# A change to a kernel

A Trainium2 kernel in raw Bass. Each change is traced through the code before it is run; then its result is given, and at the end why.

## The inputs

From the reference program:

~~~python
kernel_name = 'mk_metaformer_d1_conv_nchw256_r4_01f3b1'
~~~

The reference program's inputs, by name, type and shape:

~~~text
x: float32 [8, 64, 32, 32]
L0_conv_Wqkv: float32 [192, 64]
L0_conv_bqkv: float32 [192]
L0_conv_Wout: float32 [64, 64]
L0_conv_bout: float32 [64]
L0_ffn_Wr: float32 [64, 8]
L0_ffn_br: float32 [8]
L0_ffn_W1: float32 [8, 64, 128]
L0_ffn_b1: float32 [8, 128]
L0_ffn_W2: float32 [8, 128, 64]
L0_ffn_b2: float32 [8, 64]
L0_ffn_gamma: float32 [64]
L0_ffn_beta: float32 [64]
~~~

## The kernel

This version passes the check below. Parts that the changes do not touch are left out, as marked.

~~~python
from contextlib import ExitStack
import concourse.bass as bass
from concourse import mybir
from concourse.alu_op_type import AluOpType as ALU
F32 = mybir.dt.float32
F16 = mybir.dt.float16
BF16 = mybir.dt.bfloat16
U32 = mybir.dt.uint32
ACT = mybir.ActivationFunctionType
AX_X = mybir.AxisListType.X
P = 128
B, C, N = 8, 64, 1024
NP = B // 2
CH = N // P
G2 = 2 * CH
HALF = N // 2
HEADS = 8
D = C // HEADS
E, F = 8, 128
TOP = 2
# ... lines 21 to 29 left out
def offsets(cols):
    at, out = 0, {}
# ... lines 32 to 38 left out
def build_program(nc, x_tok, x_cha, small, w12, consts, constb, out):
    with ExitStack() as ctx:
        def sb(name, shape, dt=F32):
            return ctx.enter_context(nc.sbuf_tensor(name, shape, dt))
        def sem(name):
            return ctx.enter_context(nc.semaphore(name))
# ... lines 45 to 50 left out
        T = sb("T", [P, NP, N])
# ... lines 52 to 55 left out
        HI = sb("HI", [P, NP, N], F16)
        LO = sb("LO", [P, NP, N], F16)
        ST = sb("ST", [P, B, N], F16)
        H = sb("H", [P, 2, 2, N])
# ... lines 60 to 64 left out
        w1hl = sb("w1hl", [P, E, 2, F], F16)
        w2c = sb("w2c", [P, E * C])
        b2c = sb("b2c", [P, E])
        bst = sb("bst", [P, NP, CH, 6])
        v1 = sb("v1", [P, NP * G2])
        rt1 = sb("rt1", [P, NP, G2])
# ... lines 71 to 81 left out
        cbs = sb("cbs", [P, B])
        RW = sb("RW", [P, 2, HALF])
        bst2 = sb("bst2", [P, NP, CH, 6])
        v2 = sb("v2", [P, NP * G2])
        nwt = sb("nwt", [P, 3, NP * G2])
        r2 = sb("r2", [P, NP, G2])
        v3 = sb("v3", [P, NP, G2])
        r3 = sb("r3", [P, NP, G2])
        rd = sb("rd", [P, 2, G2])
# ... lines 91 to 97 stand in the diff
        rx = sb("rx", [P, 2, (E + 1) * B])
        rsm = sb("rsm", [P, 8, B])
        m8 = sb("m8", [P, B, 8])
        i8 = sb("i8", [P, B, 8], U32)
        wk = sb("wk", [P, B, TOP])
        w1g = sb("w1g", [P, 2, TOP, 2, 2, F], F16)
        w2g = sb("w2g", [P, 2, 2, TOP, C])
        iota = sb("iota", [P, E])
        i8f = sb("i8f", [P, TOP, B])
        hot = sb("hot", [P, TOP, B * E])
        hb = sb("hb", [P, 3, B * E])
        b1s = sb("b1s", [P, TOP, B])
        wz = sb("wz", [P, HALF], BF16)
# ... lines 111 to 115 left out
        def cf(name, p0=0, p1=P):
            a, b = OFF_C[name]
            return cst[p0:p1, a:b]
# ... lines 119 to 124 left out
            return ap.rearrange("p (q h b) -> p h q b", h=2, b=2)
        WQ, WK = slice(0, C), slice(C, 2 * C)
        pA = ctx.enter_context(nc.psum_tensor("pA", [P, N], F32))
        pB = ctx.enter_context(nc.psum_tensor("pB", [P, N], F32))
        pC = ctx.enter_context(nc.psum_tensor("pC", [P, N], F32))
# ... lines 130 to 136 stand in the diff
        def pair_view(ap):
            return ap.rearrange("p (l c) -> p l c", l=2)
        ps_g = [q[:, 0:2 * G1] for q in small_bank]
        ps_p1 = [pair_view(q[:, 260:388]) for q in small_bank]
        ps_vb = [pair_view(q[:, 0:128]) for q in small_bank]
        ps_s = [pair_view(q[:, 128:256]) for q in small_bank]
        ps_aw = pB[:, 0:HALF]
# ... lines 144 to 153 stand in the diff
        s_x = [sem(f"s_x{p}") for p in range(NP)]
        s_ut = [sem(f"s_ut{p}") for p in range(NP)]
        s_fin = [sem(f"s_fin{i}") for i in range(2 * NP)]
# ... lines 157 to 164 stand in the diff
        def split3(engine, link, b, n, src, done):
            to = slice(b, b + n)
            link(engine.tensor_copy(R3[:, to, 0, :], src))
            engine.tensor_tensor(rd[:, to, :], src, R3[:, to, 0, :], ALU.subtract)
            link(engine.tensor_tensor(R3[:, to, 1, :], src, R3[:, to, 0, :], ALU.subtract))
            engine.tensor_tensor(R3[:, to, 2, :], rd[:, to, :], R3[:, to, 1, :], ALU.subtract).then_inc(done, 1)
        def add_residual(engine, queue, p, h):
            queue.wait_ge(s["vv"], 2 * p + h + 1)
            queue.wait_ge(s["tbeta"], p + 1)
            cols = slice(h * HALF, (h + 1) * HALF)
            engine.tensor_tensor(OUT[:, p, cols], V[:, p, cols], T[:, p, cols], ALU.add).then_inc(s_fin[2 * p + h], 1)
        @block.sync
        def _(sp):
# ... lines 178 to 186 left out
            for p in range(NP):
                for half, src, done in ((0, HI, s["hi"]), (1, LO, s["lo"])):
                    sp.wait_ge(done, 2 * p + 2)
                    for h in range(2):
                        sp.dma_start(ST[half * C:(half + 1) * C, 2 * p:2 * p + 2, h * HALF:(h + 1) * HALF],
                                     src[h * C:(h + 1) * C, p, :].rearrange("c (b n) -> c b n", b=2)
                                     ).then_inc(s_st[p], 16)
# ... lines 194 to 202 left out
        def _(act):
            for p in range(2):
                act.dma_start(XT[:, p, HALF:N], x_tok[:, p, HALF:N]).then_inc(s_xh[p][1], 16)
# ... lines 206 to 208 left out
            for p in range(NP):
                for b in range(2):
                    act.dma_start(X[C:P, p, b * HALF:(b + 1) * HALF],
                                  x_cha[b * C:(b + 1) * C, p, HALF:N]).then_inc(s_x[p], 16)
            def evac_gram(g):
                act.wait_ge(s["gram"], g + 1)
                nc.scalar.copy(Gs[:, g, :], ps_g[g]).then_inc(s["gs"], 1)
            def evac_u(p):
                act.wait_ge(s["tb"], p + 1)
                nc.scalar.copy(U[:, p, :], ut[:, :]).then_inc(s["u"], 1)
# ... lines 219 to 224 left out
            def evac_b1(g):
                act.wait_ge(s["b1"], g + 1)
                nc.scalar.copy(B1s[:, g, :, :], ps_b1[g]).then_inc(s["b1s"], 1)
            def evac_mt(g):
                act.wait_ge(s["mt"], g + 1)
                nc.scalar.copy(MTs[:, 2 * g:2 * g + 2, :], ps_mt[g]).then_inc(s["mts"], 1)
            def split_w1(h):
                act.wait_ge(s["w1p"], h + 1)
                src = ps_w1[h].rearrange("p (e f) -> p e f", f=F)
# ... lines 234 to 239 stand in the diff
                nc.scalar.copy(HI[:, p, cols], UF[:, p, cols]).then_inc(s["hi"], 1)
            def add_beta(p):
                nc.scalar.activation(T[:, p, :], T[:, p, :], ACT.Identity, bias=w("beta")).then_inc(s["tbeta"], 1)
            act.wait_ge(s["wcp"], 1)
            nc.scalar.mul(wTc[:, WQ], ps_aw[:, 0:C], D ** -0.5)
            nc.scalar.copy(wTc[:, C:3 * C], ps_aw[:, C:3 * C])
            nc.scalar.mul(bqs[:, :], w("bq"), D ** -0.5)
            nc.scalar.copy(b2c[:, :], ps_aw[:, 260:260 + E])
            act.wait_ge(s["wrz"], 1)
            for h in range(2):
                nc.scalar.copy(wrbd[h * C:(h + 1) * C, h * E:(h + 1) * E],
                               ps_aw[h * C:(h + 1) * C, 3 * C:3 * C + E]).then_inc(s["wrd"], 1)
            nc.scalar.copy(wvc[:, :], ps_aw[:, 300:300 + C]).then_inc(s["wcv"], 1)
            act.wait_ge(s["bvz"], 1)
            act.wait_ge(s_wsm, 16)
            for b in range(2):
                nc.scalar.copy(bvbd[b * C:(b + 1) * C, b:b + 1], w("bv", b * C, (b + 1) * C)).then_inc(s["bvd"], 1)
# ... lines 257 to 262 left out
            evac_gram(1)
            evac_u(3)
            evac_b1(0)
            evac_mt(0)
            softmax_exp(1)
# ... lines 268 to 285 stand in the diff
            def half_tanh():
# ... lines 287 to 295 stand in the diff
                act.wait_ge(s["b1d"], k + 1)
                return b1s[:, k, 2 * p + b:2 * p + b + 1]
            def gelu(p, k, b):
                step = TOP * p + k
                bias = gelu_bias(p, k, b)
                act.wait_ge(s["mm1"], 2 * step + b + 1)
                if step >= 2:
                    act.wait_ge(s["mm2"], step - 1)
                nc.scalar.activation(H[:, step % 2, b, :], h_ps[b][:, :], ACT.Gelu, bias=bias,
                                     scale=1.0 / (S_U * S_W)).then_inc(s["gelu"], 1)
            def square_z(p):
                act.wait_ge(s["mm2"], TOP * (p + 1))
# ... lines 308 to 310 left out
                for n, b in enumerate((1, 0)):
                    if n:
                        act.wait_ge(s["zs"], 2 * p + 1)
                    cols = slice(b * HALF, (b + 1) * HALF)
                    nc.scalar.activation(SQ[:, p % 2, cols], y_ps[:, cols], ACT.Square,
                                         bias=c2[:, 2 * p + b:2 * p + b + 1]).then_inc(s["sq3"], 1)
            def evac_rows3(p):
# ... lines 318 to 320 left out
                nc.scalar.copy(RW[:, p % 2, 0:HALF // 2], pM[:, 0:HALF // 2]).then_inc(s["rw3"], 1)
            for step in range(TOP * NP):
                p, k = step // TOP, step % TOP
                if k == 1 and p >= 1:
                    square_z(p - 1)
                gelu(p, k, 0)
# ... lines 327 to 345 left out
        def _(pool):
# ... lines 347 to 351 left out
            nc.gpsimd.memset(wz[:, :], 1.0).then_inc(s["wz"], 1)
            nc.gpsimd.memset(UT[:, :, :, 0:P + 2:P + 1], 1.0).then_inc(s["ones"], 1)
            nc.gpsimd.memset(bvbd[:, :], 0.0).then_inc(s["bvz"], 1)
            def low(p, b):
                pool.wait_ge(s["hi"], 2 * p + b + 1)
                cols = slice(b * HALF, (b + 1) * HALF)
                nc.gpsimd.tensor_tensor(LO[:, p, cols], UF[:, p, cols], HI[:, p, cols],
                                        ALU.subtract).then_inc(s["lo"], 1)
            def low_w1(h):
                pool.wait_ge(s["w1f"], h + 1)
                e = slice(h * E // 2, (h + 1) * E // 2)
                nc.gpsimd.tensor_tensor(w1hl[:, e, 1, :],
                                        w1f[:, h * HALF:(h + 1) * HALF].rearrange("p (e f) -> p e f", f=F),
                                        w1hl[:, e, 0, :], ALU.subtract).then_inc(s["w1l"], 1)
            def load_expert(p, k, b):
                return nc.gpsimd.value_load(i8[0:1, 2 * p + b, k:k + 1], min_val=0, max_val=E - 1)
            def gather_w1(p, k, b, expert):
                if p >= 2:
                    pool.wait_ge(s["mm1"], 2 * TOP * (p - 1))
                nc.gpsimd.tensor_copy(w1g[:, p % 2, k, b, :, :], w1hl[:, bass.ds(expert, 1), :, :]).then_inc(s["w1g"], 1)
            def load_experts(p):
                pool.wait_ge(s["top"], 2)
                experts = [[load_expert(p, k, b) for b in range(2)] for k in range(TOP)]
                for k in range(TOP):
                    for b in range(2):
                        gather_w1(p, k, b, experts[k][b])
                return experts
            def gather_w2(p, experts):
                if p >= 2:
                    pool.wait_ge(s["mm2"], TOP * (p - 1))
                for k in range(TOP):
                    for b in range(2):
                        nc.gpsimd.tensor_tensor(w2g[:, p % 2, b, k, :], w2c[:, bass.ds(experts[k][b] * C, C)],
                                                wk[:, 2 * p + b, k:k + 1].broadcast_to([P, C]),
                                                ALU.mult).then_inc(s["g2"], 1)
            nc.gpsimd.memset(wrbd[:, :], 0.0).then_inc(s["wrz"], 1)
            nc.gpsimd.memset(brz[:, :], 0.0).then_inc(s["brzz"], 1)
            nc.gpsimd.memset(ones_m[:, :], 1.0 / (S_U * N)).then_inc(s["onesm"], 1)
# ... lines 390 to 393 left out
            nc.gpsimd.tensor_copy(brz[:, :].rearrange("p (b k e) -> p b k e", b=4, e=E)[:, :, 0, :],
                                  w("br").unsqueeze(1).broadcast_to([P, 4, E])).then_inc(s["brz"], 1)
            low_w1(0)
            low_w1(1)
            low(0, 0)
            low(0, 1)
            pool.wait_ge(s["top"], 1)
            pool.wait_ge(s["w1h"], 2)
# ... lines 402 to 411 stand in the diff
            low(1, 1)
            gather_w2(1, load_experts(1))
            for p in range(2, NP):
                low(p, 0)
# ... lines 416 to 431 left out
        def _(dve):
            count = [0]
            def link(ins, between=None):
                count[0] += 1
                ins.then_inc(s["dve"], 1)
                if between:
                    between()
                dve.wait_ge(s["dve"], count[0])
            def rsqrt(v, m, out, done, between=None, at=0):
                y, t, q = (nwt[:, i, at:at + m] for i in range(3))
                link(nc.vector.tensor_scalar(y.bitcast(U32), v.bitcast(U32), -0.5, float(0x5F3759DF), ALU.mult,
                                             ALU.add), between)
                link(nc.vector.tensor_tensor(t, y, y, ALU.mult), between)
# ... lines 445 to 451 left out
                nc.vector.scalar_tensor_tensor(out=out, in0=t, scalar=RS_A3, in1=y, op0=ALU.add,
                                               op1=ALU.mult).then_inc(done, 1)
            def token_stats(p, j):
                if p < 2 and j % (CH // 2) == 0:
                    dve.wait_ge(s_xh[p][j // (CH // 2)], 16)
# ... lines 457 to 461 left out
            def rstd1(p, n, between=None):
                cols = slice(p * G2, (p + n) * G2)
# ... lines 464 to 466 left out
            def scale1(p):
                dve.wait_ge(s["pow1"], max(p, 1))
                for j0 in (0, CH // 2):
                    j1 = j0 + CH // 2
                    nc.vector.tensor_tensor(
# ... lines 472 to 474 left out
                        .broadcast_to([P, CH // 2, 2, C]), ALU.mult).then_inc(s_ut[p], 1)
            def att_p1(g):
# ... lines 477 to 485 left out
                link(nc.vector.scalar_tensor_tensor(out=vbs[:, g, 1, :, :], in0=vbs[:, g, 0, :, :],
                                                    scalar=bqs[:, 0:1],
                                                    in1=cf("mask").unsqueeze(1).broadcast_to([P, 2, C]),
                                                    op0=ALU.mult, op1=ALU.add))
            def att_scores(g):
                dve.wait_ge(s["s_ps"], g + 1)
                link(nc.vector.tensor_tensor(sm[:, g, :, :], vbs[:, g, 1, :, :], ps_s[g], ALU.add))
                nc.vector.tensor_reduce(nmx[:, g, :], sm[:, g, :, :], AX_X, ALU.max, negate=True).then_inc(s["sms"], 1)
            def att_probs(g):
                dve.wait_ge(s["exs"], g + 1)
                link(nc.vector.reciprocal(ssum[:, g, 1, :], ssum[:, g, 0, :]))
                nc.vector.tensor_tensor(A[:, g, :, :], Ex[:, g, :, :],
                                        ssum[:, g, 1, :].unsqueeze(2).broadcast_to([P, 2, C]),
                                        ALU.mult).then_inc(s["a_sb"], 1)
            def att_bias(g):
                dve.wait_ge(s["mts"], g + 1)
                nc.vector.tensor_tensor(cbs[:, 4 * g:4 * g + 4], w("bout").broadcast_to([P, 4]), ps_cb[g],
                                        ALU.add).then_inc(s["cbs"], 1)
            def residual1(p, batches=(0, 1)):
                dve.wait_ge(s["cbs"], p // 2 + 1)
                dve.wait_ge(s_x[p], 64)
                for b in batches:
                    cols, i = slice(b * HALF, (b + 1) * HALF), 2 * p + b
                    dve.wait_ge(s["conv"], i + 1)
                    nc.vector.scalar_tensor_tensor(out=T[:, p, cols], in0=cv[:, cols], scalar=cbs[:, i:i + 1],
                                                   in1=X[:, p, cols], op0=ALU.add, op1=ALU.add).then_inc(s["t"], 1)
            def turned_stats(p, b):
                dve.wait_ge(s["tt"], 2 * p + b + 1)
                for j in range(b * CH // 2, (b + 1) * CH // 2):
                    last = nc.vector.bn_stats(bst2[:, p, j, :],
                                              tt[:, j * P:(j + 1) * P].rearrange("p (h c) -> p c h", h=2))
                last.then_inc(s["bt"], 1)
            def rstd2():
                dve.wait_ge(s["bt"], 2 * NP)
                dve.wait_ge(s["pow1"], NP - 1)
                link(nc.vector.tensor_scalar(v2[:, :].rearrange("p (k h) -> p k h", h=2), square_sums(bst2, 0, NP),
# ... lines 522 to 534 stand in the diff
                                            ps_lg[g][:, 0:2 * P].rearrange("p (b k e) -> p b e k", b=4, e=E),
                                            AX_X)
            def normal2(p, b):
                i = 2 * p + b
                dve.wait_ge(s["rb"], i + 1)
                cols = slice(b * HALF, (b + 1) * HALF)
                nc.vector.tensor_tensor(UF[:, p, cols], T[:, p, cols], rb[p][b], ALU.mult).then_inc(s["uf"], 1)
            for p in range(2):
                for j in range(CH):
# ... lines 544 to 548 left out
            for j in range(CH):
# ... lines 550 to 552 left out
            def stats_between():
                if seen[0] < CH:
# ... lines 555 to 558 left out
            while seen[0] < CH:
# ... lines 560 to 571 left out
            att_bias(0)
            att_scores(1)
            residual1(0)
            att_probs(1)
            residual1(1)
# ... lines 577 to 586 stand in the diff
            rstd2()
            weigh_scores(0)
            weigh_scores(1)
            normal2(0, 0)
            read_logits(0).then_inc(s["lr"], 1)
            link(read_logits(1))
            dve.wait_ge(s["lr"], 1)
            def be(ap):
                return ap.rearrange("p (b e) -> p b e", e=E)
            def over_e(ap):
                return ap.unsqueeze(2).broadcast_to([P, B, E])
            link(nc.vector.tensor_reduce(rsm[:, 0, :], be(rout[:, 0, :]), AX_X, ALU.max))
            nc.vector.tensor_tensor(be(rout[:, 1, :]), be(rout[:, 0, :]), over_e(rsm[:, 0, :]),
                                    ALU.subtract).then_inc(s["rx1"], 1)
            normal2(0, 1)
            dve.wait_ge(s["rexp1"], 1)
            link(nc.vector.reduce_sum(rsm[:, 1, :], be(rout[:, 2, :]), AX_X))
            link(nc.vector.reciprocal(rsm[:, 2, :], rsm[:, 1, :]))
            link(nc.vector.tensor_tensor(be(rout[:, 0, :]), be(rout[:, 2, :]), over_e(rsm[:, 2, :]), ALU.mult))
            link(nc.vector.reduce_sum(rsm[:, 3, :], rout[:, 0, :].rearrange("p (b e) -> p e b", e=E), AX_X))
            link(nc.vector.reciprocal(rsm[:, 4, :], rsm[:, 3, :]))
            link(nc.vector.tensor_scalar(rsm[:, 5, :], rsm[:, 4, :], CAPACITY / N, 1.0, ALU.mult, ALU.min))
            link(nc.vector.tensor_tensor(be(rout[:, 3, :]), be(rout[:, 0, :]),
                                         rsm[:, 5, :].unsqueeze(1).broadcast_to([P, B, E]), ALU.mult))
            def largest(i):
                return nc.vector.max(m8[:, i, :], rout[:, 3, i * E:(i + 1) * E])
            def indices(i):
                return nc.vector.max_index(i8[:, i, :], m8[:, i, :], rout[:, 3, i * E:(i + 1) * E])
# ... lines 615 to 617 left out
            indices(1).then_inc(s["top"], 1)
# ... lines 619 to 622 left out
            nc.vector.tensor_tensor(be(rx[:, 0, 0:B * E]), be(rout[:, 3, :]),
                                    m8[:, :, 0:1].broadcast_to([P, B, E]), ALU.subtract).then_inc(s["rx2"], 1)
            normal2(1, 0)
            dve.wait_ge(s["rexp2"], 1)
            link(nc.vector.tensor_scalar(rx[:, 0, :], rx[:, 1, :], -1.0, 1.0, ALU.mult, ALU.add))
            link(nc.vector.reciprocal(rx[:, 1, :], rx[:, 0, :]))
            link(nc.vector.reduce_sum(rsm[:, 0, :], be(rx[:, 1, 0:B * E]), AX_X))
            link(nc.vector.tensor_scalar(rsm[:, 1, :], rsm[:, 0, :], E / 2.0, None, ALU.subtract))
# ... lines 631 to 643 stand in the diff
            dve.wait_ge(s["top"], 2)
            dve.wait_ge(s["iota"], E)
            for k in range(TOP):
                last = nc.vector.tensor_copy(i8f[:, k, :], i8[:, :, k])
            link(last)
            for k in range(TOP):
                last = nc.vector.tensor_tensor(be(hot[:, k, :]), iota[:, :].unsqueeze(1).broadcast_to([P, B, E]),
                                               over_e(i8f[:, k, :]), ALU.is_equal)
            link(last)
            for k in range(TOP):
                last = nc.vector.tensor_tensor(be(hb[:, k, :]), be(hot[:, k, :]),
                                               w("b1T").unsqueeze(1).broadcast_to([P, B, E]), ALU.mult)
            link(last)
            for k in range(TOP):
                nc.vector.reduce_sum(b1s[:, k, :], be(hb[:, k, :]), AX_X).then_inc(s["b1d"], 1)
            dve.wait_ge(s["wkd"], 1)
            dve.wait_ge(s["b1d"], TOP)
            for k in range(TOP):
                last = nc.vector.tensor_tensor(be(hb[:, k, :]), be(hot[:, k, :]), over_e(wk[:, :, k]), ALU.mult)
            link(last)
            link(nc.vector.tensor_tensor(hb[:, 2, :], hb[:, 0, :], hb[:, 1, :], ALU.add))
            link(nc.vector.tensor_tensor(be(hb[:, 0, :]), be(hb[:, 2, :]),
                                         b2c[:, :].unsqueeze(1).broadcast_to([P, B, E]), ALU.mult))
            nc.vector.reduce_sum(c2[:, :], be(hb[:, 0, :]), AX_X).then_inc(s["c2d"], 1)
            dve.wait_ge(s["c2d"], 1)
            def evac_z(p):
                dve.wait_ge(s["mm2"], TOP * (p + 1))
                for b in range(2):
                    if b:
                        dve.wait_ge(s["sq3"], 2 * p + 1)
                    cols, i = slice(b * HALF, (b + 1) * HALF), 2 * p + b
                    nc.vector.tensor_scalar(ZS[:, p, cols], y_ps[:, cols], c2[:, i:i + 1], w("gamma"),
                                            ALU.add, ALU.mult).then_inc(s["zs"], 1)
            def rstd3(p):
                dve.wait_ge(s["mom3"], p + 1)
                pm = moments_of(pM)
                nc.vector.tensor_scalar(by_half(v3[:, p, :]), pm[:, 0], RSQRT, RSQRT * EPS_T, ALU.mult,
                                        ALU.add).then_inc(s["red3"], 1)
                dve.wait_ge(s["red3"], p + 1)
                if p == 0:
                    dve.wait_ge(s["pow2"], 1)
# ... lines 685 to 692 left out
            def scale_z(p, h):
                dve.wait_ge(s["rb3"], 2 * p + h + 1)
                cols = slice(h * HALF, (h + 1) * HALF)
                nc.vector.tensor_tensor(V[:, p, cols], ZS[:, p, cols], rb3[p][h], ALU.mult).then_inc(s["vv"], 1)
# ... lines 697 to 717 left out
        def _(pe):
            mm = nc.tensor.matmul
            def half(ap, b):
                return ap[b * C:(b + 1) * C]
# ... lines 722 to 737 left out
                    last = nc.tensor.transpose(ut[:, j * P:(j + 1) * P], UT[:, p, j, 1:P + 1], cf("ident"))
# ... lines 739 to 756 left out
            def att_b1(g):
                pe.wait_ge(s["a_sb"], g + 1)
                for l in range(2):
                    for b in range(2):
                        last = mm(half(ps_b1[g][:, l, :], b), half(A[:, g, l, :], b), half(w("woT"), b),
                                  start=True, stop=True)
                last.then_inc(s["b1"], 1)
            def att_mt(g):
                pe.wait_ge(s["b1s"], g + 1)
                for l in range(2):
                    for b in range(2):
                        mm(half(ps_mt[g][:, l, :], b), half(wvc[:, :], b), half(B1s[:, g, l, :], b),
                           start=True, stop=True)
                pe.wait_ge(s["bvd"], 2)
                for l in range(2):
                    for h in range(2):
                        last = mm(half(ps_cb[g][:, 2 * l:2 * l + 2], h), B1s[:, g, l, :], bvbd[:, :],
                                  start=True, stop=True)
                last.then_inc(s["mt"], 1)
            def conv(p, b):
                pe.wait_ge(s["mts"], p // 2 + 1)
                pe.wait_ge(s["u"], p + 1)
                if p >= 1:
                    pe.wait_ge(s["t"], 2 * p + b - 1)
                for h in range(2):
                    last = mm(half(cv[:, b * HALF:(b + 1) * HALF], h), half(MTs[:, p, :], b),
                              half(U[:, p, h * HALF:(h + 1) * HALF], b), start=True, stop=True)
                last.then_inc(s["conv"], 1)
            def turn_t(p, b):
                pe.wait_ge(s["t"], 2 * p + b + 1)
                if p == 0:
                    pe.wait_ge(s["u"], NP)
                else:
                    pe.wait_ge(s["bt"], 2 * p + b - 1)
                for j in range(b * CH // 2, (b + 1) * CH // 2):
                    last = nc.tensor.transpose(tt[:, j * P:(j + 1) * P], T[:, p, j * P:(j + 1) * P], cf("ident"))
# ... lines 793 to 804 stand in the diff
                    last = mm(bank[32 * q:32 * (q + 1), k * 256:(k + 1) * 256], cf("mean2"),
                              src[:, q * 256:(q + 1) * 256], start=True, stop=True)
                return last
            def moment_columns(bank, n, rw, done):
                for k in range(n):
                    last = nc.tensor.transpose(bank[:, k * P:(k + 1) * P], rw[:, k * P:(k + 1) * P], cf("ident"))
                last.then_inc(done, 1)
            def turn(dst, l):
                return nc.tensor.transpose(dst, R3[:, l, :, :].rearrange("p k g -> p (k g)"), cb("identb"))
            def spread(dst, j0, n, p):
                for k in range(n):
                    j = j0 + k
                    last = mm(dst[:, k * P:(k + 1) * P], cb("sel")[0:3 * G2, j * P:(j + 1) * P],
                              RR[:, p % 2, :], start=True, stop=True)
                return last
            def spread2(p, b):
# ... lines 821 to 830 stand in the diff
                else:
                    pe.wait_ge(s["uf"], 2 + b + 1)
                for k in range(CH // 2):
                    for h in range(2):
                        i = 2 * (b * CH // 2 + k) + h
# ... lines 836 to 850 stand in the diff
            def spread3(p, h):
                pe.wait_ge(s["rr3"], p + 1)
                if 2 * p + h >= 1 and p < NP - 1:
                    pe.wait_ge(s["vv"], 2 * p + h)
                spread(rb3[p][h], h * CH // 2, CH // 2, p).then_inc(s["rb3"], 1)
            def centre_w1(h):
                pe.wait_ge(s_w12, 16)
                mm(ps_w1[h], cf("cend", 0, C), w12_sb[0:C, h * HALF:(h + 1) * HALF], start=True,
                   stop=True).then_inc(s["w1p"], 1)
            def centre_w2():
                pe.wait_ge(s["w1h"], 2)
                pe.wait_ge(s["w1f"], 2)
                for e in range(E):
                    last = mm(ps_w2[:, e * C:(e + 1) * C], w12_sb[C:P, e * F:(e + 1) * F], cf("cend", C, P)[:, 0:C],
                              start=True, stop=True)
                last.then_inc(s["w2p"], 1)
            def warm_up(n):
                pe.wait_ge(s["wz"], 1)
                for _ in range(n):
# ... lines 870 to 876 stand in the diff
            mm(ps_aw[:, 0:3 * C + E], cf("cen2"), w("wT"), start=True, stop=True)
            mm(ps_aw[:, 260:260 + E], cf("cen2"), w("b2T"), start=True, stop=True)
            for b in range(2):
                last = mm(half(ps_aw[:, 300:300 + C], b), half(w("wvT"), b), half(cf("cend"), b)[:, 0:C],
                          start=True, stop=True)
# ... lines 882 to 899 left out
            conv(0, 0)
            conv(0, 1)
            centre_w1(1)
            conv(1, 0)
            conv(1, 1)
            att_b1(1)
            turn_t(0, 0)
# ... lines 907 to 924 stand in the diff
            spread2(0, 1)
            for b in range(2):
# ... lines 927 to 954 stand in the diff
                if p >= 1:
                    pe.wait_ge(s["zs"], 2 * p)
                    pe.wait_ge(s["sq3"], 2 * p)
                pe.wait_ge(s_st[p], 64)
                for b in range(2):
# ... lines 960 to 979 stand in the diff
            def rows3(p):
                pe.wait_ge(s["sq3"], 2 * p + 2)
                if p >= 1:
                    pe.wait_ge(s["red3"], p)
                moment_rows(pM, 0, SQ[:, p % 2, :]).then_inc(s["row3"], 1)
            def columns3(p):
                pe.wait_ge(s["rw3"], p + 1)
                moment_columns(pM, 2, RW[:, p % 2, :], s["mom3"])
            def turn3(p):
                pe.wait_ge(s["s3"], p + 1)
# ... lines 990 to 1000 stand in the diff
                    rows3(q + 1)
                if odd and q >= 0:
# ... lines 1003 to 1019 stand in the diff
                    turn3((step - 4) // TOP)
def kernel(x, L0_conv_Wqkv, L0_conv_bqkv, L0_conv_Wout, L0_conv_bout, L0_ffn_Wr, L0_ffn_br, L0_ffn_W1, L0_ffn_b1,
           L0_ffn_W2, L0_ffn_b2, L0_ffn_gamma, L0_ffn_beta):
    import ml_dtypes
# ... lines 1024 to 1029 left out
    def rows(a):
        return np.broadcast_to(np.asarray(a)[None, :], (P, a.shape[0]))
    wqkv, bqkv, wout = np.asarray(L0_conv_Wqkv), np.asarray(L0_conv_bqkv), np.asarray(L0_conv_Wout)
    parts = {
        "wT": twice(np.concatenate([wqkv.T, np.asarray(L0_ffn_Wr)], axis=1)),
        "wvT": twice(wqkv[2 * C:].T), "bk": rows(bqkv[C:2 * C]),
        "woT": twice(wout.T.reshape(D, HEADS, C).transpose(1, 0, 2).reshape(C, C)),
        "b2T": twice(np.asarray(L0_ffn_b2).T), "b1T": np.asarray(L0_ffn_b1).T, "br": rows(L0_ffn_br),
# ... lines 1038 to 1045 left out
    x_tok = np.ascontiguousarray(np.asarray(x).reshape(NP, 2, C, CH, P).transpose(4, 0, 3, 1, 2).reshape(P, NP, N))
    x_cha = np.ascontiguousarray(np.asarray(x).reshape(NP, P, N).transpose(1, 0, 2))
# ... lines 1048 to 1076 left out
~~~

## The check

Each version is built for the chip and then run in the instruction-level simulator with its race detector on. The run must end, and the outputs must be finite and agree with the reference within bounds. A version can fail by a data race, a semaphore race, a deadlock, NaN or inf, wrong values, a read of memory that it has not written, or a refusal by the build. The simulator fills memory that was never written with NaN and refuses most reads of bytes that still belong to an earlier tile. The race detector takes semaphore waits and drains, with what follows from them, as order. Queue order serves between TensorE's matmuls and transposes, except in the row-tile case below; on another engine it does not order a compute instruction's write after an earlier compute instruction's read, whatever the distance. It also counts as data races, when nothing orders them, two engines on one PSUM bank and 32-partition quadrant, reads included; two matmuls from different row tiles of one tiling mode into one bank and quadrant; and two Pool instructions in which different Q7 cores both read or both write the same 16 partitions, the cores being counted from each operand's start partition. A wait on an engine's compute instruction covers its earlier compute instructions. Most reads of SBUF or PSUM bytes last written under another tensor's name are refused, padding included.

## Change 1, to the kernel above

~~~diff
--- before.py
+++ after.py
@@ -91,7 +91,8 @@
         R3 = sb("R3", [P, 2, 3, G2], BF16)
         RR = sb("RR", [3 * G2, 2, P], BF16)
         sw = sb("sw", [P, NP * P])
-        wrbd = sb("wrbd", [P, 2 * E])
+        wrbd = sb("wrbd", [P, 32])
+        SR = sb("SR", [P, 2, 2 * P])
         brz = sb("brz", [P, 2 * P])
         ones_m = sb("ones_m", [P, P])
         rout = sb("rout", [P, 4, B * E])
@@ -130,7 +131,7 @@
         pS = ctx.enter_context(nc.psum_tensor("pS", [P, HALF], F32))
         pM = ctx.enter_context(nc.psum_tensor("pM", [P, HALF], F32))
         ut, cv, tt = pA, pC, pA
-        rb = [[pB[:, 0:HALF], pB[:, HALF:N]], [pM[:, :], pS[:, :]], [pC[:, 0:HALF], pC[:, HALF:N]], [pM[:, :], pS[:, :]]]
+        rb = [[pB[:, HALF:N], pA[:, HALF:N]], [pS[:, :], pM[:, :]], [pC[:, 0:HALF], pC[:, HALF:N]], [pS[:, :], pM[:, :]]]
         h_ps, y_ps = [pA, pB], pC
         G1 = P + 2
         small_bank = [pS, pB]
@@ -144,10 +145,10 @@
         ps_b1, ps_mt, ps_cb = ps_p1, ps_vb, [q[:, 388:392] for q in small_bank]
         ps_w1 = [pM[:, :], pB[:, HALF:N]]
         ps_w2 = pB[:, HALF:N]
-        ps_sc = pM
+        ps_st, ps_sc = pM, [pS, pB]
         ps_rt3 = [q[0:3 * G2, 0:P // 2].bitcast(BF16) for q in (pS, pS, pS, pB)]
         rb3 = [[pS[:, :], pS[:, :]]] * (NP - 1) + [[pB[:, HALF:N], pA[:, HALF:N]]]
-        ps_lg = [pS, pA[:, 0:HALF]]
+        ps_lg = [pM, pA[:, 0:HALF]]
         s_cst, s_cstb, s_wsm, s_w12 = sem("s_cst"), sem("s_cstb"), sem("s_wsm"), sem("s_w12")
         s_xt = [sem(f"s_xt{p}") for p in range(NP)]
         s_xh = [[sem(f"s_xh{p}{h}") for h in range(2)] for p in range(2)]
@@ -157,8 +158,8 @@
         s_st = [sem(f"s_st{p}") for p in range(NP)]
         s_out = [sem(f"s_out{p}") for p in range(NP)]
         names = ("ones wz iota onesm brzz brz wrz wrd w1f wcp wcv bvz bvd gram gs tb u p1 p1s s_ps sms exs a_sb b1 b1s mt mts "
-                 "cbs conv t w1p w1h w1l w2p w2v pow1 tt bt sc red2 pow2 rb uf hi lo lgm lg lr rexp1 rexp2 "
-                 "half_tanh rx1 rx2 rx3 wkd top w1g_first w1g "
+                 "cbs conv t st sr w1p w1h w1l w2p w2v pow1 tt bt sc red2 pow2 rb uf hi lo lgm lg lr rexp1 rexp2 "
+                 "half_tanh rx1 rx2 rx3 wkd top w1g "
                  "g2 b1d c2d mm1 gelu mm2 zs sq3 row3 rw3 mom3 red3 pow3 s3 rt3 rr3 rb3 vv tbeta dve pool").split()
         s = {n: sem("s_" + n) for n in names}
         block = ctx.enter_context(nc.Block())
@@ -234,6 +235,11 @@
                 e = slice(h * E // 2, (h + 1) * E // 2)
                 nc.scalar.mul(w1hl[:, e, 0, :], src, S_W).then_inc(s["w1h"], 1)
                 nc.scalar.mul(w1f[:, h * HALF:(h + 1) * HALF], ps_w1[h], S_W).then_inc(s["w1f"], 1)
+            def evac_scores(p):
+                act.wait_ge(s["st"], p + 1)
+                if p >= 2:
+                    act.wait_ge(s["sc"], p - 1)
+                nc.scalar.copy(SR[:, p % 2, :], ps_st[:, 0:2 * P]).then_inc(s["sr"], 1)
             def round_hi(p, b):
                 act.wait_ge(s["uf"], 2 * p + b + 1)
                 cols = slice(b * HALF, (b + 1) * HALF)
@@ -268,18 +274,16 @@
             split_w1(1)
             evac_b1(1)
             evac_mt(1)
+            evac_scores(0)
             act.wait_ge(s["w2p"], 1)
             nc.scalar.copy(w2c[:, :], ps_w2).then_inc(s["w2v"], 1)
+            for p in range(1, NP):
+                evac_scores(p)
             round_hi(0, 0)
             round_hi(0, 1)
             act.wait_ge(s["rx1"], 1)
             nc.scalar.activation(rout[:, 2, :], rout[:, 1, :], ACT.Exp).then_inc(s["rexp1"], 1)
             nc.scalar.activation(gtab[:, :], w("bout"), ACT.Gelu)
-            act.wait_ge(s["top"], 1)
-            first = {(0, 0): nc.scalar.value_load(i8[0:1, 0, 0:1], min_val=0, max_val=E - 1)}
-            act.wait_ge(s["w1h"], 2)
-            act.wait_ge(s["w1l"], 2)
-            nc.scalar.copy(w1g[:, 0, 0, 0, :, :], w1hl[:, bass.ds(first[0, 0], 1), :, :]).then_inc(s["w1g_first"], 1)
             act.wait_ge(s["rx2"], 1)
             nc.scalar.activation(rx[:, 1, :], rx[:, 0, :], ACT.Tanh, scale=0.5).then_inc(s["rexp2"], 1)
             round_hi(1, 0)
@@ -287,9 +291,8 @@
                 act.wait_ge(s["rx3"], 1)
                 nc.scalar.activation(rsm[:, 7, :], rsm[:, 6, :], ACT.Tanh, scale=0.5).then_inc(s["half_tanh"], 1)
             def first_expert(k, b):
-                if (k, b) not in first:
-                    first[k, b] = nc.scalar.value_load(i8[0:1, b, k:k + 1], min_val=0, max_val=E - 1)
-                return first[k, b]
+                act.wait_ge(s["top"], 1)
+                return nc.scalar.value_load(i8[0:1, b, k:k + 1], min_val=0, max_val=E - 1)
             def gelu_bias(p, k, b):
                 if p == 0:
                     return w("b1T")[:, bass.ds(first_expert(k, b), 1)]
@@ -402,10 +405,11 @@
             pool.wait_ge(s["w1l"], 2)
             pool.wait_ge(s["w2v"], 1)
             experts = [[0, 0], [0, 0]]
-            for k, b in ((0, 1), (1, 0), (1, 1)):
-                experts[k][b] = load_expert(0, k, b)
-                gather_w1(0, k, b, experts[k][b])
-            experts[0][0] = load_expert(0, 0, 0)
+            for b in range(2):
+                experts[1][b] = load_expert(0, 1, b)
+                gather_w1(0, 1, b, experts[1][b])
+            for b in range(2):
+                experts[0][b] = load_expert(0, 0, b)
             low(1, 0)
             pool.wait_ge(s["wkd"], 1)
             gather_w2(0, experts)
@@ -522,13 +526,15 @@
                                              RSQRT / (C * S_U ** 2), RSQRT * EPS_T / S_U ** 2, ALU.mult, ALU.add))
                 rsqrt(v2[:, :], NP * G2, r2[:, :, :].rearrange("p n k -> p (n k)"), s["pow2"])
             def weigh_scores(g):
-                dve.wait_ge(s["sc"], NP)
+                dve.wait_ge(s["sc"], 2 * g + 2)
                 dve.wait_ge(s["pow2"], 1)
-                cols = slice(2 * g * P, (2 * g + 2) * P)
-                nc.vector.tensor_tensor(sw[:, cols].rearrange("p (k e) -> p k e", e=E),
-                                        ps_sc[:, cols].rearrange("p (k e) -> p k e", e=E),
-                                        r2[:, 2 * g:2 * g + 2, :].rearrange("p n k -> p (n k)").unsqueeze(2)
-                                        .broadcast_to([P, 2 * G2, E]), ALU.mult).then_inc(s["lgm"], 1)
+                for p in range(2 * g, 2 * g + 2):
+                    src = ps_sc[g][:, p % 2 * 2 * P:(p % 2 + 1) * 2 * P].rearrange("p (j r) -> p j r", r=32)[:, :, 0:2 * E]
+                    last = nc.vector.tensor_tensor(sw[:, p * P:(p + 1) * P].rearrange("p (j h e) -> p j h e", h=2, e=E),
+                                                   src.rearrange("p j (h e) -> p j h e", h=2),
+                                                   r2[:, p, :].rearrange("p (j h) -> p j h", h=2).unsqueeze(3)
+                                                   .broadcast_to([P, CH, 2, E]), ALU.mult)
+                last.then_inc(s["lgm"], 1)
             def read_logits(g):
                 dve.wait_ge(s["lg"], g + 1)
                 return nc.vector.reduce_sum(rout[:, 0, 4 * g * E:(4 * g + 4) * E].rearrange("p (b e) -> p b e", e=E),
@@ -577,10 +583,10 @@
             turned_stats(0, 0)
             att_bias(1)
             turned_stats(0, 1)
+            residual1(2)
             turned_stats(1, 0)
-            residual1(2)
+            residual1(3)
             turned_stats(1, 1)
-            residual1(3)
             for p in range(2, NP):
                 for b in range(2):
                     turned_stats(p, b)
@@ -631,13 +637,13 @@
             link(nc.vector.reciprocal(rsm[:, 2, :], rsm[:, 1, :]))
             nc.vector.scalar_tensor_tensor(out=rsm[:, 6, :], in0=rx[:, 1, B * E:], scalar=1.0, in1=rsm[:, 2, :],
                                            op0=ALU.subtract, op1=ALU.mult).then_inc(s["rx3"], 1)
+            dve.wait_ge(s["half_tanh"], 1)
+            nc.vector.tensor_scalar(wk[:, :, 0], rsm[:, 7, :], -0.5, 0.5, ALU.mult, ALU.add)
+            nc.vector.tensor_scalar(wk[:, :, 1], rsm[:, 7, :], 0.5, 0.5, ALU.mult, ALU.add).then_inc(s["wkd"], 1)
             normal2(1, 1)
             for i in range(2, B):
                 last = indices(i)
             last.then_inc(s["top"], 1)
-            dve.wait_ge(s["half_tanh"], 1)
-            nc.vector.tensor_scalar(wk[:, :, 0], rsm[:, 7, :], -0.5, 0.5, ALU.mult, ALU.add)
-            nc.vector.tensor_scalar(wk[:, :, 1], rsm[:, 7, :], 0.5, 0.5, ALU.mult, ALU.add).then_inc(s["wkd"], 1)
             for p in range(2, NP):
                 for b in range(2):
                     normal2(p, b)
@@ -793,12 +799,24 @@
                 last.then_inc(s["tt"], 1)
             def scores(p):
                 pe.wait_ge(s["t"], 2 * p + 2)
-                pe.wait_ge(s["wrd"], 2)
                 if p == 0:
+                    pe.wait_ge(s["wrd"], 2)
+                    pe.wait_ge(s["w1h"], 1)
                     pe.wait_ge(s["w1f"], 1)
-                for j in range(CH):
-                    last = mm(ps_sc[:, p * P + j * 2 * E:p * P + (j + 1) * 2 * E], T[:, p, j * P:(j + 1) * P], wrbd[:, :],
+                else:
+                    pe.wait_ge(s["sr"], p)
+                for q in range(4):
+                    chunks = T[:, p, :].rearrange("p (b q n) -> p q b n", b=2, q=4)[:, q]
+                    last = mm(ps_st[32 * q:32 * (q + 1), 0:2 * P].rearrange("p (b n) -> p b n", b=2), wrbd[:, :], chunks,
                               start=True, stop=True)
+                last.then_inc(s["st"], 1)
+            def turn_scores(p):
+                pe.wait_ge(s["sr"], p + 1)
+                pe.wait_ge(s["cbs"], p // 2 + 1)
+                pe.wait_ge(s["mts"], p // 2 + 1)
+                for b in range(2):
+                    at = (p % 2 * 2 + b) * P
+                    last = nc.tensor.transpose(ps_sc[p // 2][:, at:at + P], SR[:, p % 2, b * P:(b + 1) * P], cf("ident"))
                 last.then_inc(s["sc"], 1)
             def moment_rows(bank, k, src):
                 for q in range(4):
@@ -821,10 +839,9 @@
                 pe.wait_ge(s["pow2"], 1)
                 if p == 0:
                     pe.wait_ge(s["w2v"], 1)
-                    pe.wait_ge(s["cbs"], 2)
-                    pe.wait_ge(s["mts"], 2)
+                    pe.wait_ge(s["bt"], 2 * NP)
                 elif p == 1:
-                    pe.wait_ge(s["lgm"], 2)
+                    pe.wait_ge(s["lgm"], 1)
                     pe.wait_ge(s["rx1"], 1)
                 elif p == 2:
                     pe.wait_ge(s["t"], 2 * NP)
@@ -836,15 +853,15 @@
                         last = mm(half(rb[p][b][:, k * P:(k + 1) * P], h), r2[:, p, i:i + 1].broadcast_to([P, C]),
                                   cf("ident"), start=True, stop=True)
                 last.then_inc(s["rb"], 1)
-            def logits(g):
-                cols = slice(2 * g * P, (2 * g + 2) * P)
+            def bias_logits(g):
                 pe.wait_ge(s["brz"], 1)
                 if g == 0:
-                    pe.wait_ge(s["cbs"], 1)
-                    pe.wait_ge(s["mts"], 1)
+                    pe.wait_ge(s["sr"], NP)
                 else:
                     pe.wait_ge(s["bt"], 2 * NP)
                 mm(ps_lg[g][:, 0:2 * P], cf("ident"), brz[:, :], start=True, stop=False)
+            def logits(g):
+                cols = slice(2 * g * P, (2 * g + 2) * P)
                 pe.wait_ge(s["lgm"], g + 1)
                 pe.wait_ge(s["onesm"], 1)
                 mm(ps_lg[g][:, 0:2 * P], ones_m[:, :], sw[:, cols], start=False, stop=True).then_inc(s["lg"], 1)
@@ -870,7 +887,7 @@
                     mm(pM[:, :], wz[:, 0:P], wz[:, :], start=True, stop=True)
             def keep_awake(n):
                 for _ in range(n):
-                    mm(pA[:, HALF:N], wz[:, 0:P], wz[:, :], start=True, stop=True)
+                    mm(pB[:, 0:HALF], wz[:, 0:P], wz[:, :], start=True, stop=True)
             warm_up(20)
             pe.wait_ge(s_cst, 16)
             pe.wait_ge(s_wsm, 16)
@@ -907,18 +924,26 @@
             att_mt(1)
             turn_t(0, 1)
             conv(2, 0)
+            conv(2, 1)
             turn_t(1, 0)
-            conv(2, 1)
+            scores(0)
             conv(3, 0)
             turn_t(1, 1)
             conv(3, 1)
-            scores(0)
+            turn_scores(0)
+            scores(1)
+            turn_t(2, 0)
+            turn_t(2, 1)
+            turn_scores(1)
+            scores(2)
+            turn_t(3, 0)
+            turn_t(3, 1)
+            turn_scores(2)
+            scores(3)
             centre_w2()
-            for p in range(2, NP):
-                for b in range(2):
-                    turn_t(p, b)
-                scores(p - 1)
-            scores(3)
+            turn_scores(3)
+            bias_logits(0)
+            bias_logits(1)
             spread2(0, 0)
             logits(0)
             logits(1)
@@ -927,28 +952,34 @@
                 spread2(1, b)
             for b in range(2):
                 spread2(2, b)
-            pe.wait_ge(s["bt"], 2 * NP)
-            keep_awake(8)
-            def up(step):
+            pe.wait_ge(s["lgm"], 2)
+            keep_awake(6)
+            pe.wait_ge(s["w1h"], 2)
+            pe.wait_ge(s["w1l"], 2)
+            def first_up(b):
+                pe.wait_ge(s["top"], 1)
+                expert = nc.tensor.value_load(i8[0:1, b, 0:1], min_val=0, max_val=E - 1)
+                if b == 0:
+                    pe.wait_ge(s_st[0], 64)
+                for a in range(2):
+                    for h in range(2):
+                        cols = slice(h * HALF, (h + 1) * HALF)
+                        last = mm(h_ps[b][:, cols], w1hl[:, bass.ds(expert, 1), a, :], ST[:, b, cols],
+                                  start=(a == 0), stop=(a == 1))
+                last.then_inc(s["mm1"], 1)
+            def up(step, b):
                 p, k = step // TOP, step % TOP
-                for b in range(2):
-                    if step == 0 and b == 0:
-                        pe.wait_ge(s["w1g_first"], 1)
-                    else:
-                        pe.wait_ge(s["w1g"], 2 * step + b)
-                    if step >= 1:
-                        pe.wait_ge(s["gelu"], 2 * (step - 1) + b + 1)
-                    elif b == 1:
-                        pe.wait_ge(s["uf"], 2)
-                    for n, (a, src, done) in enumerate(((0, HI, s["hi"]), (1, HI, s["hi"]), (0, LO, s["lo"]))):
-                        if k == 0 and n != 1:
-                            pe.wait_ge(done, 2 * p + b + 1)
-                        for h in range(2):
-                            last = mm(h_ps[b][:, h * HALF:(h + 1) * HALF],
-                                      w1g[h * C:(h + 1) * C, p % 2, k, b, a, :],
-                                      src[h * C:(h + 1) * C, p, b * HALF:(b + 1) * HALF],
-                                      start=(n == 0), stop=(n == 2))
-                    last.then_inc(s["mm1"], 1)
+                pe.wait_ge(s["w1g"], 2 * step + b - 1)
+                pe.wait_ge(s["gelu"], 2 * (step - 1) + b + 1)
+                for n, (a, src, done) in enumerate(((0, HI, s["hi"]), (1, HI, s["hi"]), (0, LO, s["lo"]))):
+                    if k == 0 and n != 1:
+                        pe.wait_ge(done, 2 * p + b + 1)
+                    for h in range(2):
+                        last = mm(h_ps[b][:, h * HALF:(h + 1) * HALF],
+                                  w1g[h * C:(h + 1) * C, p % 2, k, b, a, :],
+                                  src[h * C:(h + 1) * C, p, b * HALF:(b + 1) * HALF],
+                                  start=(n == 0), stop=(n == 2))
+                last.then_inc(s["mm1"], 1)
             def residual3(p):
                 if p == 0:
                     pe.wait_ge(s["uf"], 6)
@@ -960,20 +991,16 @@
                     for h in range(2):
                         mm(half(y_ps[:, b * HALF:(b + 1) * HALF], h), cb("cenr"),
                            ST[:, 2 * p + b, h * HALF:(h + 1) * HALF], start=True, stop=False)
-            def down(step, between=None):
+            def down(step, b):
                 p, k = step // TOP, step % TOP
-                if k == 0:
-                    residual3(p)
-                pe.wait_ge(s["gelu"], 2 * (step + 1))
-                pe.wait_ge(s["g2"], 2 * (step + 1))
-                for b in range(2):
-                    for h in range(2):
-                        last = mm(half(y_ps[:, b * HALF:(b + 1) * HALF], h), w2g[:, p % 2, b, k, :],
-                                  H[:, step % 2, b, h * HALF:(h + 1) * HALF],
-                                  start=False, stop=(k == TOP - 1))
-                    if b == 0 and between:
-                        between()
-                last.then_inc(s["mm2"], 1)
+                pe.wait_ge(s["gelu"], 2 * step + b + 1)
+                pe.wait_ge(s["g2"], 2 * step + b + 1)
+                for h in range(2):
+                    last = mm(half(y_ps[:, b * HALF:(b + 1) * HALF], h), w2g[:, p % 2, b, k, :],
+                              H[:, step % 2, b, h * HALF:(h + 1) * HALF],
+                              start=False, stop=(k == TOP - 1))
+                if b == 1:
+                    last.then_inc(s["mm2"], 1)
             def keep_awake_at_end(n):
                 for _ in range(n):
                     mm(h_ps[0][:, 0:HALF], cb("identb"), cb("sel")[:, 0:HALF], start=True, stop=True)
@@ -990,11 +1017,19 @@
                 if 1 <= p < NP - 1:
                     pe.wait_ge(s["vv"], 2 * p)
                 turn(ps_rt3[p], p % 2).then_inc(s["rt3"], 1)
-            for step in range(TOP * NP + 4):
+            for b in range(2):
+                first_up(b)
+            up(1, 0)
+            residual3(0)
+            down(0, 0)
+            up(1, 1)
+            down(0, 1)
+            for step in range(2, TOP * NP + 4):
                 q, odd = (step - 5) // TOP, step % TOP
                 if step < TOP * NP:
-                    up(step)
-                if step == 0:
+                    for b in range(2):
+                        up(step, b)
+                if step == TOP:
                     for b in range(2):
                         spread2(3, b)
                 if step > TOP * NP and odd and q + 1 < NP:
@@ -1003,17 +1038,18 @@
                     spread3(q, 0)
                 if step < TOP * NP and odd and q + 1 >= 0:
                     rows3(q + 1)
-                def between():
-                    if step > TOP * NP and odd and q + 1 < NP:
-                        columns3(q + 1)
-                    if odd and q >= 0:
-                        spread3(q, 1)
-                    if step < TOP * NP and odd and q + 1 >= 0:
-                        columns3(q + 1)
-                if 1 <= step <= TOP * NP:
-                    down(step - 1, between)
-                else:
-                    between()
+                if step <= TOP * NP:
+                    if step % TOP == 1:
+                        residual3(step // TOP)
+                    down(step - 1, 0)
+                if step > TOP * NP and odd and q + 1 < NP:
+                    columns3(q + 1)
+                if odd and q >= 0:
+                    spread3(q, 1)
+                if step < TOP * NP and odd and q + 1 >= 0:
+                    columns3(q + 1)
+                if step <= TOP * NP:
+                    down(step - 1, 1)
                 if not odd and 0 <= (step - 4) // TOP < NP:
                     if step >= TOP * NP:
                         keep_awake_at_end(7 if step == TOP * NP else 9)
~~~

### Trace

1. The hunks in order.
- `wrbd` widens to [P,32]; `SR` is added as [P,2,256] F32.
- `rb` moves: p=0 to pB bank 1 and pA bank 1, p=1 and p=3 to pS, pM.
- `ps_st` = pM; `ps_sc` = [pS, pB]; `ps_lg[0]` = pM.
- Semaphores `st`, `sr` are added and `w1g_first` removed.
- ACT gains `evac_scores`, called once before the `w2p` wait and three times after it; its early expert copy goes.
- Pool gathers only k=1 for p=0.
- DVE: `weigh_scores` reads the 32-wide layout; `residual1(2)` and `residual1(3)` move up; `wk` moves before `normal2(1, 1)`.
- PE: `scores` is rewritten, `turn_scores` and `bias_logits` are new, the `spread2` waits change, `keep_awake` writes pB bank 0, the call order changes, `first_up` is new, and `up`/`down` go per b.

2. Shapes of the scores. `scores(p)` writes `ps_st[32 * q:32 * (q + 1), 0:2 * P]` from a [P,32] stationary operand and a [P,2,128] moving one, where chunk j = 4b+q. That is 256 columns, within one bank, in four column tiles with the same full row tile, so no two row tiles meet. After `turn_scores`, column 128b+32q+r is 32j+r, which is what `rearrange("p (j r) -> p j r", r=32)[:, :, 0:2 * E]` reads. `sw` keeps its index 16j+8h+e. Columns 16 to 31 of `wrbd` come from `nc.gpsimd.memset(wrbd[:, :], 0.0)`, which covers the full new width, and ACT waits on `wrz` before its copies. Values and initialization close.

3. Banks of the scores. pM held `ps_w1[0]`; `scores(0)` waits `w1h` ≥ 1 and `w1f` ≥ 1, which are ACT's two reads. Later scores wait `sr` ≥ p. pS and pB bank 0 held attention results; `turn_scores(p)` waits `cbs` and `mts` ≥ p//2+1, covering the DVE and ACT readers. SR slot p%2: `evac_scores(2)` waits `sc` ≥ 1 and `evac_scores(3)` waits `sc` ≥ 2, so the transposes of p-2 are over. No race is seen here.

4. Is the reordered convolution part live? PE runs `conv(2, 0)` (t ≥ 3), `conv(2, 1)` (t ≥ 4), `turn_t(1, 0)` (t ≥ 3, bt ≥ 1), `scores(0)` (t ≥ 2), `conv(3, 0)` (t ≥ 5), `turn_t(1, 1)` (bt ≥ 2), `conv(3, 1)` (t ≥ 6). DVE has t=4 after `residual1(1)`, gives bt=1 and bt=2 from `turned_stats(0, 0)` and `(0, 1)`, and then `residual1(2)` needs conv ≥ 5 and 6, which PE has issued, and gives t=5 and 6. `turned_stats(1, 0)` needs tt ≥ 3, satisfied. `residual1(3)` needs conv 7 and 8, also reachable. This part is live.

5. Is the new loop between ACT and PE live? ACT's order after `evac_mt(1)` is:
 - `evac_scores(0)`: waits `st` ≥ 1, sets sr=1;
 - `act.wait_ge(s["w2p"], 1)`, then the `w2c` copy;
 - `for p in range(1, NP): evac_scores(p)`: sets sr=2, 3, 4.

 PE's order after `conv(3, 1)` is:
 - `turn_scores(0)`: sr ≥ 1, passes, sc=1;
 - `scores(1)`: waits t ≥ 4 and sr ≥ 1, passes, st=2;
 - `turn_t(2, 0)`: t ≥ 5, bt ≥ 3; `turn_t(2, 1)`: t ≥ 6, bt ≥ 4; both pass, since DVE reaches `turned_stats(1, 1)`;
 - `turn_scores(1)`: `pe.wait_ge(s["sr"], p + 1)` is sr ≥ 2;
 - then `scores(2)`, `turn_t(3, ...)`, `turn_scores(2)`, `scores(3)`, and only then `centre_w2()`.

 sr=2 is produced by `evac_scores(1)`, which stands behind ACT's wait for `w2p` ≥ 1. `w2p` is incremented by `last.then_inc(s["w2p"], 1)` at the end of `centre_w2`, four calls or more behind PE's wait for sr ≥ 2. Each engine executes its own stream, and a wait holds the instructions behind it.

6. Can anything break that cycle? `sr` is a new name, and its only increment is in `evac_scores`. Its four calls are all printed in the contiguous hunk. For `w2p`, the printed producer is `centre_w2`, and its call is printed unchanged after `scores(3)`. In the version before, `scores(0)` was directly followed by `centre_w2()`, and no ACT score copy was needed between scores, so the same ACT wait was harmless there. A second, earlier `centre_w2()` would have to lie in the omitted lines 882 to 899. It would need `w1f` ≥ 2, which follows `centre_w1(1)`, printed after that region, so such a call would itself block ahead of `centre_w1(1)`. The cycle does not depend on timing.

7. The rest, briefly. `spread2(0, b)` waits `w2v` and bt ≥ 8, covering pB bank 1 and the old `tt` in pA bank 1. `spread2(1, b)` waits `rx1`, which follows both logit reads, and `lgm`, so pS and pM are free. `keep_awake` waits lgm ≥ 2 before it overwrites pB bank 0. The bias matmul into pM stays the open group there until `logits(0)`, as `spread2(0, 0)` writes another bank.

8. Expert part. Pool's w1g counts are now 1 and 2 for p=0, then 3 to 6 for p=1. `up(1, 0)` waits 2+0-1=1, `up(2, 0)` waits 3, `up(3, 1)` waits 6, so the counts agree. `first_up` reads `ST`, whose partitions 0:64 hold HI and 64:128 hold LO; the four DMAs make `s_st[0]` = 64, matching the wait. They were issued after `hi` and `lo` ≥ 2, which also orders the reads in `up(1, b)`. `top` ≥ 1 follows `normal2(0, 1)` on DVE, so pA and pB are free. Whether the builder takes the [P,1,F] stationary operand is not shown, and the Trainium skill does not say.

9. Weighing. The new reads of PSUM and SBUF are ordered. The decisive place is step 5: PE waits in `turn_scores(1)` for sr ≥ 2, ACT waits for w2p ≥ 1, and each increment is behind the other's wait. This holds on every schedule and comes before the expert code runs. The forecast is a deadlock between ACT and TensorE.

Verdict before the run: it deadlocks (chance of passing: 2 in 100).

### Result

The version deadlocked.

~~~text
DeadlockException: Deadlock detected!
simulate(): machine quiescent with 17 timeline(s) still parked — deadlock:
  core 0 I-1010: parked on SemWait { wait: SyncWait { sync_type: semaphore, id: 174, ant_name: Some("s_tt"), wait_mode: sem_ge_imm, wait_value: Some(7), wait_reg: None }, receive_overhead_ns: 7 }
  core 0 I-1543: parked on SemWait { wait: SyncWait { sync_type: semaphore, id: 167, ant_name: Some("s_sr"), wait_mode: sem_ge_imm, wait_value: Some(2), wait_reg: None }, receive_overhead_ns: 12 }
  core 0 I-178: parked on SemWait { wait: SyncWait { sync_type: semaphore, id: 171, ant_name: Some("s_w2p"), wait_mode: sem_ge_imm, wait_value: Some(1), wait_reg: None }, receive_overhead_ns: 8 }
[cut]
~~~

## Trying a fix

Step 5 already found this fault. The message parks I-1543 on `s_sr` ≥ 2, `turn_scores(1)`, and I-178 on `s_w2p` ≥ 1, ACT's wait before `w2c`; `s_tt` ≥ 7 is DVE's consequent wait in `turned_stats(3, 0)`. The rest is cut. The wait must follow all score copies.

~~~diff
--- before.py
+++ after.py
@@ -276,8 +276,8 @@
             evac_mt(1)
             evac_scores(0)
+            for p in range(1, NP):
+                evac_scores(p)
             act.wait_ge(s["w2p"], 1)
             nc.scalar.copy(w2c[:, :], ps_w2).then_inc(s["w2v"], 1)
-            for p in range(1, NP):
-                evac_scores(p)
             round_hi(0, 0)
             round_hi(0, 1)
~~~

The score copies now need only `st` and `sc`, which TensorE produces before `centre_w2()`. `w2p` then frees the `w2c` copy, and `spread2(0, 0)` still waits for `w2v` before reusing pB bank 1. No count changes. The main risk is a second cycle hidden by the first: DVE now waits for `half_tanh` before `normal2(1, 1)`, while the call of `half_tanh()` on ACT lies in left-out lines and may stand behind a wait for `uf` ≥ 4. Chance of passing: 73 in 100.

The patched version passed the check.

The pass confirms that all four score copies can run before ACT's `w2p` wait, and the feared `half_tanh` cycle, a guess at left-out lines, did not appear; the patched version was not run on a chip. The patch cures the fault and gives up only the early place of the `w2c` copy. "The wait must follow all score copies" is too strong: before `evac_scores(3)`, or with `centre_w2()` right after `scores(0)`, it would also be live.

## Why change 1 failed

The cause is the cycle of waits told in steps 5 and 6, and the messages show both of its waits. A chip would hang as well (not run); the Trainium skill's page on debugging hangs names an unsatisfiable set of semaphore waits as a usual cause.

The trace in hindsight. The forecast was right, and steps 5 and 6 decided it. Step 6 touched the left-out region and excluded an earlier `centre_w2()` by its `w1f` ≥ 2 wait, against `centre_w1(1)` printed later. Step 8 left open whether the builder takes the `bass.ds(expert, 1)` stationary operand; the failing run reached simulation and the patched version, with `first_up` unchanged, passed, so the builder and simulator take it. That pass also agrees with the orderings in steps 3, 4 and 7, in the simulator only.

To carry over. When a change makes one engine's stream need copies by another between its steps, list both streams in order and check that no copy stands behind a wait whose increment, directly or through a third engine, needs an instruction that comes later in the first stream than the wait for that copy.
